# A change to a kernel

A Trainium2 kernel in raw Bass for eight cores. Each change is traced through the code before it is run; then its result is given, and at the end why.

## The inputs

From the reference program:

~~~python
kernel_name = 'mk_sandwich_d1_jaxref_1024_717a54'
~~~

The reference program's inputs, by name, type and shape, before any split over the cores:

~~~text
L0_attn_x: float32 [8, 4096, 1024]
L0_attn_norm1_w: float32 [1024]
L0_attn_norm1_b: float32 [1024]
L0_attn_gate_w: float32 [1024, 2048]
L0_attn_gate_b: float32 [2048]
L0_attn_state_w: float32 [1024, 1024]
L0_attn_state_b: float32 [1024]
L0_attn_out_w: float32 [1024, 1024]
L0_attn_out_b: float32 [1024]
L0_attn_norm2_w: float32 [1024]
L0_attn_norm2_b: float32 [1024]
L0_attn_mlp_w1: float32 [1024, 4096]
L0_attn_mlp_b1: float32 [4096]
L0_attn_mlp_w2: float32 [4096, 1024]
L0_attn_mlp_b2: float32 [1024]
L0_ffn_router_w: float32 [1024, 8]
L0_ffn_router_b: float32 [8]
L0_ffn_sw1: float32 [1024, 2048]
L0_ffn_sb1: float32 [2048]
L0_ffn_sw2: float32 [2048, 1024]
L0_ffn_sb2: float32 [1024]
L0_ffn_rw1: float32 [8, 1024, 2048]
L0_ffn_rb1: float32 [8, 2048]
L0_ffn_rw2: float32 [8, 2048, 1024]
L0_ffn_rb2: float32 [8, 1024]
~~~

## The kernel

This version passes the check below. Parts that the changes do not touch are left out, as marked.

~~~python
import numpy as np
from contextlib import ExitStack
import concourse.bass as bass
import concourse.mybir as mybir
from concourse.bass_utils import run_bass_kernel_spmd
F32 = mybir.dt.float32
BF16 = mybir.dt.bfloat16
I32 = mybir.dt.int32
AF = mybir.ActivationFunctionType
ALU = mybir.AluOpType
AX = mybir.AxisListType
D = 1024
DC = 8
TT = 512
TC = 4
HM = 4096
HF = 2048
NE = 8
# ... lines 19 to 24 stand in the diff
    man += [("mlp_w2", kq * 1024, fh * 512) for fh in range(2) for kq in range(4)]
    return man
def _ring_order(NT):
    order = [("out", 0, nh) for nh in range(2)]
    for t in range(NT):
        order += [("mlp1", t, q) for q in range(8)]
        if t + 1 < NT:
            order += [("out", t + 1, nh) for nh in range(2)]
        order += [("mlp2", t, i) for i in range(8)]
    return order
def build(S):
# ... lines 36 to 42 stand in the diff
    dy = nc.dram_tensor("y", [S, D], F32, kind="ExternalOutput")
    dw = {}
    for nm, shp in [
        ("gate_w", [D, 2 * D]), ("state_w", [D, D]), ("out_w", [D, D]),
        ("mlp_w1", [D, HM]), ("mlp_w2", [HM, D]),
        ("sw1", [D, HF]), ("sw2", [HF, D]), ("router_w", [D, NE]),
        ("rw1", [NE, D, HF]), ("rw2", [NE, HF, D]),
        ("state_b", [128, D]), ("out_b", [1, D]),
        ("mlp_b2", [1, D]), ("router_b", [1, NE]),
        ("sb2", [1, D]), ("rb2", [1, NE * D]),
        ("state_b_c", [128, 8]), ("gate_b_c", [128, 16]), ("mlp_b1_c", [128, 32]),
        ("sb1_c", [128, 16]), ("rb1_r", [NE * 128, 16]),
        ("n1w_c", [128, 8]), ("n1b_c", [128, 8]), ("n2w_c", [128, 8]), ("n2b_c", [128, 8]),
    ]:
        dw[nm] = nc.dram_tensor(nm, shp, F32, kind="ExternalInput")
    d_id = nc.dram_tensor("ident_f32", [128, 128], F32, kind="ExternalInput")
    d_bconst = nc.dram_tensor("bconst", [128, 512], BF16, kind="ExternalInput")
    d_slot0 = nc.dram_tensor("slot0", [NSL, 2], I32, kind="ExternalInput")
    d_pairs = nc.dram_tensor("pairs", [128, 4 * NCH], I32, kind="ExternalInput")
    d_iota = nc.dram_tensor("iotas", [128, 64], F32, kind="ExternalInput")
    man = _ring_pieces()
    ring = _ring_order(NT)
    RIDX = {k: g for g, k in enumerate(ring)}
    NPIECE = len(man)
    wcache = nc.dram_tensor("wcache", [NPIECE, 128, 4096], BF16, kind="Internal")
    ec1 = [nc.dram_tensor(f"ec1{h}", [NE * 128, 8192], BF16, kind="Internal") for h in "ab"]
    ec2 = [nc.dram_tensor(f"ec2{h}", [NE * 128, 8192], BF16, kind="Internal") for h in "ab"]
    sc1 = nc.dram_tensor("sc1", [128, 8 * HF], BF16, kind="Internal")
    sc2 = nc.dram_tensor("sc2", [128, 16 * D], BF16, kind="Internal")
    yd = nc.dram_tensor("yd", [NT, 128, 4096], BF16, kind="Internal")
    x1d = nc.dram_tensor("x1d", [S, D], F32, kind="Internal")
    xtd = nc.dram_tensor("xtd", [NT, 128, 4096], BF16, kind="Internal")
    xnd = nc.dram_tensor("xnd", [S, D], BF16, kind="Internal")
    sld = nc.dram_tensor("sld", [NSL, 2], I32, kind="Internal")
    ysd = nc.dram_tensor("ysd", [2 * S + NSL, D], F32, kind="Internal")
    ctx = ExitStack()
    sb = lambda n, s, d=F32: ctx.enter_context(nc.sbuf_tensor(n, s, d))
# ... lines 80 to 83 left out
    iotas = sb("iotas_s", [128, 64])
    IO_E, IO_E4, IO_P, IO_J = 0, 8, 16, 20
    rowsb = sb("rowsb", [1, 2048 + 16], BF16)
    rb2all = sb("rb2all", [NE + 1, 1024], BF16)
    w2kT = sb("w2kT", [NE + 1, S], BF16)
# ... lines 89 to 117 left out
    ridx = sb("ridx", [128, 2 * NCH], I32)
    wts = sb("wts", [128, 2 * NCH])
    cnt = sb("cnt", [128, 8])
    cnti = sb("cnti", [128, 8], I32)
# ... lines 122 to 131 stand in the diff
    pairs = sb("pairs_s", [128, 4 * NCH], I32)
    A0 = (nc.sbuf_base + 31) // 32 * 32
    K = 1024
    at = lambda n, off, s, d=F32: nc.alloc_sbuf_tensor_at(n, s, d, offset=A0 + off * K)
# ... lines 136 to 145 left out
    Bys = [at(f"Bys{i}", 152 + 8 * i, [128, 4096], BF16) for i in range(2)]
# ... lines 147 to 149 left out
    RS = [at(f"RS{i}", 8 * i if i < 4 else 112, [128, 4096], BF16) for i in range(NR)]
    H1 = [at("H1a", 32, [128, 8192], BF16), at("H1b", 136, [128, 8192], BF16)]
    M = [at("M0", 48, [128, 4096]), at("M1", 64, [128, 4096])]
    XB = at("XB", 96, [128, 4096])
    x2T = at("x2T", 120, [128, 4096], BF16)
# ... lines 155 to 162 stand in the diff
           [at("EW2ba", 80, [128, 8192], BF16), at("EW2bb", 96, [128, 8192], BF16)]]
    XG = [at(f"XG{i}", 128 + 2 * i, [128, D], BF16) for i in range(4)]
    OF = [at(f"OF{i}", 136 + 4 * i, [128, D]) for i in range(3)]
    RB = [at(f"RB{i}", 148 + i, [128, 16]) for i in range(2)]
    HE = [at(f"HE{i}", 152 + 8 * i, [128, 16 * GT], BF16) for i in range(2)]
    XT = [at(f"XT{i}", 168 + 4 * i, [128, 8 * GT], BF16) for i in range(2)]
    SW2 = at("SW2", 0, [128, 16 * D], BF16)
    SW1 = at("SW1", 48, [128, 8 * HF], BF16)
    HS = [at("HS0", 32, [128, 8192], BF16), at("HS1", 112, [128, 8192], BF16)]
    AC = [at(f"AC{i}", 80 + 4 * i, [128, D]) for i in range(4)]
    XR = [at(f"XR{i}", 96 + 4 * i, [128, D]) for i in range(3)]
    GA = [at(f"GA{i}", o, [128, D]) for i, o in enumerate((108, 128, 132, 136, 140, 144, 168, 172))]
    XL = [at("XL0", 160, [128, 4096], BF16), at("XL1", 152, [128, 4096], BF16)]
    h1 = lambda c, o0, o1: H1[c // 16][:, (c % 16) * 512 + o0:(c % 16) * 512 + o1]
# ... lines 177 to 190 stand in the diff
    sm = {n: ctx.enter_context(nc.semaphore(n)) for n in names}
# ... lines 192 to 199 stand in the diff
    on = lambda ap: bass.IndirectOffsetOnAxis(ap=ap, axis=0)
    kcn = lambda d, r0_, c0, n: d[r0_:r0_ + 1024, c0:c0 + n].rearrange("(c p) n -> p c n", p=128)
    PNO = {"out": 0, "mlp1": 2, "mlp2": 10}
    def piece_used(g):
        kind, t, i = ring[g]
        if kind == "out":
            return sm["p_out"], 8 * t + 4 * i + 4
        if kind == "mlp1":
            return sm["p_h1"], 32 * t + 4 * i + 4
# ... lines 209 to 215 stand in the diff
    convs += [(sc1.ap().rearrange("p (c n) -> p c n", n=HF)[:, :, h * 1024:(h + 1) * 1024],
               kcn(dw["sw1"].ap(), 0, h * 1024, 1024)) for h in range(2)]
    convs += [(sc2.ap().rearrange("p (c n) -> p c n", n=D)[:, h * 8:(h + 1) * 8, :],
               kcn(dw["sw2"].ap(), h * 1024, 0, 1024)) for h in range(2)]
    NCONV = len(convs)
    def sync_program(q):
        q.dma_start(fold(X0[0]), rows_t(dx, 0)).then_inc(c_x[0], 16)
        q.dma_start(ident[:, :], d_id.ap()).then_inc(sm["c_qb"], 16)
        for c0, name, n in cols:
            q.dma_start(colsb[:, c0:c0 + n], dw[name].ap()).then_inc(sm["c_qb"], 16)
# ... lines 226 to 241 stand in the diff
                q.wait_ge(sm["p_gate"], 16 * NT)
            elif g == NR - 1:
                q.wait_ge(sm["p_delta"], NT)
# ... lines 245 to 266 stand in the diff
                q.wait_ge(sm["p_sh"], 16 * (t - 1))
            q.dma_start(XL[t % 2][:, :], xtd.ap()[t]).then_inc(sm[f"c_xl{t % 2}"], 16)
        def load_rows(n):
            if n >= 4:
                q.wait_ge(sm["v_acc2"], 2 * (n - 4) + 2)
            for i in range(2):
                s = (2 * n + i) % 8
                q.dma_start(GA[s][:, :], ysd.ap()[i * S + n * 128:i * S + (n + 1) * 128, :]).then_inc(sm[f"c_ga{s}"], 16)
        def load_rest(n):
            if n >= 3:
# ... lines 277 to 282 stand in the diff
        q.wait_ge(sm["p_e1"], 16 * NG)
        q.dma_start(SW2[:, :], sc2.ap()).then_inc(sm["c_sw2"], 16)
        for n in range(3):
            load_rest(n)
        q.wait_ge(sm["p_e2"], 4 * NG)
        load_tile(1)
        for i in range(3):
            q.wait_ge(sm[f"c_of{i}"], 16 * (2 * NG // 3))
# ... lines 291 to 300 left out
                q.dma_start(chunk(dy, n), AC[tc][:, :]).then_inc(sm[f"c_y{tc}"], 16)
                if n + 3 < NCH:
                    load_rest(n + 3)
# ... lines 304 to 309 stand in the diff
            g.dma_start(gw3[:, :, i * 512:(i + 1) * 512],
                        kcn(dw["gate_w"].ap(), 0, i * 512, 512)).then_inc(sm[f"c_g{i}"], 16)
        for i in range(2):
            g.dma_start(st3[:, :, i * 512:(i + 1) * 512],
                        kcn(dw["state_w"].ap(), 0, i * 512, 512)).then_inc(sm[f"c_s{i}"], 16)
        g.wait_ge(sm["v_one"], 1)
        g.dma_start(rowsb[:, 0:1024], dw["out_b"].ap()).then_inc(sm["c_qgb"], 16)
        g.dma_start(rowsb[:, 1024:2048], dw["mlp_b2"].ap()).then_inc(sm["c_qgb"], 16)
        g.dma_start(rowsb[:, 2048:2048 + NE], dw["router_b"].ap()).then_inc(sm["c_qgb"], 16)
        g.dma_start(rb2all[0:NE, :],
                    dw["rb2"].ap()[0:1, :].rearrange("o (e f) -> (o e) f", f=D)).then_inc(sm["c_qgb"], 16)
        g.dma_start(rb2all[NE:NE + 1, :], dw["sb2"].ap()).then_inc(sm["c_qgb"], 16)
# ... lines 322 to 333 stand in the diff
                    src, k0, n0 = man[i]
# ... lines 335 to 371 stand in the diff
                for i in range(2):
                    k = i * NCH + n
# ... lines 374 to 392 stand in the diff
            for h in range(2):
                k = 2 * j + h
                g.indirect_dma_start(out=pt[:, 2 * k:2 * k + 2], out_offset=None, in_=sld.ap(),
                                     in_offset=on(oidx[:, h * NG + j:h * NG + j + 1])).then_inc(sm[f"c_pt{j % 3}"], 16)
        def load_x(j):
            par = j % 2
# ... lines 399 to 401 left out
            for h in range(2):
                k = 2 * j + h
                g.indirect_dma_start(out=XG[2 * par + h][:, :], out_offset=None, in_=xnd.ap(),
                                     in_offset=on(pt[:, 2 * k + 1:2 * k + 2])).then_inc(sm[f"c_xg{par}"], 16)
        def load_bias(j):
# ... lines 407 to 440 stand in the diff
            if j + 2 < NG:
                load_x(j + 2)
# ... lines 443 to 453 stand in the diff
            g = RIDX[(kind, t, i)]
            pe.wait_ge(sm[f"c_r{g % NR}"], 16 * (g // NR + 1))
            return RS[g % NR]
        def tr1(t, fc):
            if fc >= 4:
                pe.wait_ge(sm["a_xnf"], 8 * t + fc - 4 + 1)
            elif t >= 1:
                pe.wait_ge(sm["a_gg"], 8 * (t - 1) + 4 + fc + 1)
            for tcj in range(TC):
                ins = pe.transpose(BK(fc % 4)[:, tcj * 128:(tcj + 1) * 128],
                                   Ftn[:, tcj * 1024 + fc * 128: tcj * 1024 + (fc + 1) * 128], ident[:, :])
            ins.then_inc(sm["p_tr1"], 1)
        def gate(t):
            pe.wait_ge(sm["v_xnb"], 8 * (t + 1))
            for half in range(2):
                for fo in range(8):
                    if t == 0 and fo % 4 == 0:
                        pe.wait_ge(sm[f"c_g{2 * half + fo // 4}"], 16)
                    if half == 1 and fo < 4:
                        pe.wait_ge(sm["v_xg"], 8 * t + 4 + fo + 1)
                    elif half == 0 and fo >= 4:
                        pe.wait_ge(sm["v_xg"], 8 * t + fo - 4 + 1)
                    elif half == 1:
                        pe.wait_ge(sm["a_gg"], 8 * t + fo - 4 + 1)
                    for kc in range(DC):
                        c0 = kc * 2048 + half * 1024 + fo * 128
                        ins = pe.matmul(BK(fo % 4), GW[:, c0:c0 + 128], Bxn[:, kc * 512:(kc + 1) * 512],
                                        start=(kc == 0), stop=(kc == DC - 1))
                    ins.then_inc(sm["p_gate"], 1)
        def delta(t):
# ... lines 484 to 487 left out
            for kc in range(DC):
                ins = pe.matmul(BK(7), wbar[:, kc * 128:(kc + 1) * 128], Bxn[:, kc * 512:(kc + 1) * 512],
                                start=(kc == 0), stop=(kc == DC - 1))
            ins.then_inc(sm["p_delta"], 1)
        def state(t, fo):
            if t == 0 and fo % 4 == 0:
                pe.wait_ge(sm[f"c_s{fo // 4}"], 16)
            if fo == 0:
                pe.wait_ge(sm["v_xg"], 8 * (t + 1))
                pe.wait_ge(sm["a_gg"], 8 * (t + 1))
            for which in range(2):
# ... lines 499 to 504 left out
                for kc in range(DC):
                    c0 = kc * 1024 + fo * 128
# ... lines 507 to 510 left out
        def out(t):
            pe.wait_ge(sm[f"c_yl{t % 2}"], 16 * (t // 2 + 1))
            for nh in range(2):
                ws = piece("out", t, nh)
                for tc in range(TC):
# ... lines 516 to 529 left out
                    pe.matmul(BK(2 + n % 2), ones_b, rowsb[0:1, nh * 512:(nh + 1) * 512],
                              start=False, stop=True).then_inc(sm["p_out"], 1)
        def tr2(t):
# ... lines 533 to 535 left out
            for fc in range(DC):
                if fc >= 3:
                    pe.wait_ge(sm["a_x2"], 8 * t + fc - 3 + 1)
# ... lines 539 to 542 left out
        def mlp1(t, q):
# ... lines 544 to 546 left out
            for fl in range(4):
                hc = 4 * q + fl
                if hc >= 2:
                    pe.wait_ge(sm["a_h1"], 32 * t + hc - 2 + 1)
# ... lines 551 to 553 left out
                ins.then_inc(sm["p_h1"], 1)
        def mlp2(t, fh):
            if fh == 0:
                pe.wait_ge(sm["a_h1"], 32 * (t + 1))
                if t >= 1:
                    pe.wait_ge(sm["v_fin"], 4 * t)
# ... lines 560 to 571 left out
        def tr3(t):
            pe.wait_ge(sm["v_tn4"], t + 1)
# ... lines 574 to 580 left out
        def router(t):
            pe.wait_ge(sm["v_fin"], 4 * (t + 1))
# ... lines 583 to 606 left out
        pe.wait_ge(sm["c_qb"], NQB)
        pe.wait_ge(sm["v_tn"], 1)
        for fc in range(DC):
            tr1(0, fc)
        for t in range(NT):
# ... lines 612 to 614 left out
            if more:
                pe.wait_ge(sm["v_tn"], t + 2)
                for fc in range(4):
                    tr1(t + 1, fc)
            for fo in range(8):
# ... lines 620 to 623 left out
                if not more and fo == 3:
                    pe.wait_ge(sm["c_qgb"], NQGB)
                    out(0)
        tr2(0)
        for t in range(NT):
# ... lines 629 to 633 left out
            mlp1(t, 6)
            if t >= 1:
                router(t - 1)
            mlp1(t, 7)
# ... lines 638 to 653 left out
    def tensor_experts(pe):
        def transposed(j):
            par = j % 2
            pe.wait_ge(sm[f"c_xg{par}"], 32 * (j // 2 + 1))
            if j >= 2:
                pe.wait_ge(sm["p_e1"], 16 * (j - 1))
            for q in range(2):
                if j >= 1:
                    pe.wait_ge(sm["a_he"], 16 * (j - 1) + 13 + q)
                for kk in range(4):
                    for h in range(2):
                        ins = pe.transpose(BKB(q)[:, kk * GT + h * 128:kk * GT + (h + 1) * 128],
                                           XG[2 * par + h][:, (4 * q + kk) * 128:(4 * q + kk + 1) * 128], identb)
                ins.then_inc(sm["p_xt"], 1)
        pe.wait_ge(sm["a_wt"], NT)
        transposed(0)
        for j in range(NG):
            par = j % 2
# ... lines 672 to 681 stand in the diff
                    pe.wait_ge(sm["a_he"], 16 * (j - 1) + 12 + hc + 1)
                w = EW1[par][hc // 8]
                for kc in range(DC):
                    o = kc * 1024 + (hc % 8) * 128
                    ins = pe.matmul(BK(hc % 4)[:, 0:GT], w[:, o:o + 128],
                                    XT[par][:, kc * GT:(kc + 1) * GT], start=(kc == 0), stop=(kc == DC - 1))
                ins.then_inc(sm["p_e1"], 1)
            if j + 1 < NG:
# ... lines 690 to 699 stand in the diff
                        pe.wait_ge(sm["v_of"], 4 * (j - 1) + n + 1)
                    for k in range(8):
                        kl = 8 * h + k
                        ins = pe.matmul(BK(4 + n), HE[par][:, kl * GT + tc * 128:kl * GT + (tc + 1) * 128],
                                        EW2[par][h][:, k * D + fh * 512:k * D + (fh + 1) * 512],
# ... lines 705 to 709 left out
    def tensor_shared(pe):
        def first(t):
            pe.wait_ge(sm[f"c_xl{t % 2}"], 16 * (t // 2 + 1))
            for hc in range(16):
                if 16 * t + hc >= 4:
                    pe.wait_ge(sm["a_sh"], 16 * t + hc - 4 + 1)
                for kc in range(DC):
                    ins = pe.matmul(BK(hc % 4), SW1[:, kc * HF + hc * 128:kc * HF + (hc + 1) * 128],
                                    XL[t % 2][:, kc * 512:(kc + 1) * 512], start=(kc == 0), stop=(kc == DC - 1))
                ins.then_inc(sm["p_sh"], 1)
        pe.wait_ge(sm["c_sw1"], 16)
        pe.wait_ge(sm["a_he"], 16 * NG)
        first(0)
        pe.wait_ge(sm["c_sw2"], 16)
        pe.wait_ge(sm["v_of"], 4 * NG)
        for t in range(NT):
            if t + 1 < NT:
                first(t + 1)
            pe.wait_ge(sm["a_sh"], 16 * (t + 1))
            for tc in range(TC):
                for fh in range(2):
# ... lines 731 to 734 left out
                    for kl in range(16):
                        pe.matmul(BK(bk), HS[t % 2][:, kl * 512 + tc * 128:kl * 512 + (tc + 1) * 128],
                                  SW2[:, kl * D + fh * 512:kl * D + (fh + 1) * 512], start=(kl == 0), stop=False)
                    pe.matmul(BK(bk), w2kT[:, t * TT + tc * 128:t * TT + (tc + 1) * 128],
                              rb2all[:, fh * 512:(fh + 1) * 512], start=False, stop=True).then_inc(sm["p_sw2"], 1)
    def scalar_program(s):
        def xnf(t, fc):
            s.wait_ge(sm["p_tr1"], 8 * t + fc + 1)
            s.activation(XNF[:, fc * 512:(fc + 1) * 512], BK(fc % 4), AF.Identity,
                         scale=colsb[:, CB_N1W + fc:CB_N1W + fc + 1],
                         bias=colsb[:, CB_N1B + fc:CB_N1B + fc + 1]).then_inc(sm["a_xnf"], 1)
        def to_x2(t):
            for fc in range(DC):
                s.wait_ge(sm["p_tr2"], 8 * t + fc + 1)
                s.activation(x2T[:, fc * 512:(fc + 1) * 512], BK(fc % 3), AF.Identity,
                             scale=colsb[:, CB_N2W + fc:CB_N2W + fc + 1],
                             bias=colsb[:, CB_N2B + fc:CB_N2B + fc + 1]).then_inc(sm["a_x2"], 1)
# ... lines 752 to 757 left out
        s.wait_ge(sm["c_qb"], NQB)
        s.wait_ge(sm["v_one"], 1)
        for fc in range(DC):
            xnf(0, fc)
        for t in range(NT):
# ... lines 763 to 773 left out
            else:
                s.wait_ge(sm["v_scan"], 8 * t)
# ... lines 776 to 780 left out
            if t + 1 < NT:
                s.wait_ge(sm["v_xg"], 8 * (t + 1))
# ... lines 783 to 785 left out
        for t in range(NT):
            for hc in range(32):
                if t == 0 and hc == 16:
                    s.wait_ge(sm["v_scan"], 8 * NT)
                s.wait_ge(sm["p_h1"], 32 * t + hc + 1)
                s.activation(h1(hc, 0, 512), BK(hc % 2), AF.Gelu,
                             bias=colsb[:, CB_MLP1 + hc:CB_MLP1 + hc + 1]).then_inc(sm["a_h1"], 1)
# ... lines 793 to 800 left out
        for j in range(NG):
            par = j % 2
            s.wait_ge(sm[f"c_rb{par}"], 16 * (j // 2 + 1))
            if j >= 2:
                s.wait_ge(sm["p_e2"], 4 * (j - 1))
            for hc in range(16):
                s.wait_ge(sm["p_e1"], 16 * j + hc + 1)
                s.activation(HE[par][:, hc * GT:(hc + 1) * GT], BK(hc % 4)[:, 0:GT], AF.Gelu,
                             bias=RB[par][:, hc:hc + 1]).then_inc(sm["a_he"], 1)
        for t in range(NT):
            for hc in range(16):
                s.wait_ge(sm["p_sh"], 16 * t + hc + 1)
                if hc == 0 and t < 2:
                    s.wait_ge(sm["p_e2"], 4 * NG)
                elif hc == 0:
                    s.wait_ge(sm["p_sw2"], 8 * (t - 1))
                s.activation(HS[t % 2][:, hc * 512:(hc + 1) * 512], BK(hc % 4), AF.Gelu,
                             bias=colsb[:, CB_SB1 + hc:CB_SB1 + hc + 1]).then_inc(sm["a_sh"], 1)
    def vector_program(v):
# ... lines 820 to 850 left out
        def stats0(t):
            c0, q0 = TC * t, 4 * (t % 2)
# ... lines 853 to 864 left out
        def normed0(t):
            if t >= 1:
                v.wait_ge(sm["p_tr1"], 8 * t)
            normed(Ftn, X0[t % 2], cols4(mean0, TC * t), cols4(r01, 4 * (t % 2))).then_inc(sm["v_tn"], 1)
        def to_bf16(t, fc):
            v.wait_ge(sm["a_xnf"], 8 * t + fc + 1)
            v.tensor_copy(Bxn[:, fc * 512:(fc + 1) * 512], XNF[:, fc * 512:(fc + 1) * 512]).then_inc(sm["v_xnb"], 1)
        def residual(t):
            v.wait_ge(sm[f"c_m{t % 2}"], 16 * (t // 2 + 1))
            normed(M[t % 2], M[t % 2], cols4(mean0, TC * t), cols4(r0, TC * t))
            v.drain()
        def after_out(t):
            m = M[t % 2]
            for n in range(8):
                nh, tc = n // 4, n % 4
                o = tc * 1024 + nh * 512
                v.wait_ge(sm["p_out"], 8 * t + n + 1)
                v.tensor_tensor(m[:, o:o + 512], BK(2 + n % 2), m[:, o:o + 512], ALU.add).then_inc(sm["v_mid"], 1)
# ... lines 883 to 892 left out
        def after_mlp(t, fh):
            m = M[t % 2]
            for tc in range(TC):
                o = tc * 1024 + fh * 512
                v.wait_ge(sm["p_mlp"], 8 * t + 4 * fh + tc + 1)
                v.tensor_tensor(m[:, o:o + 512], BK(4 + tc), m[:, o:o + 512], ALU.add).then_inc(sm["v_bout"], 1)
# ... lines 899 to 903 left out
        def leave(t):
            m = M[t % 2]
            aggregate(stx, mvx)
            newton(rr[:, :], mvx[:, 1:8:2], 4)
            normed(m, m, cols4(mvx, 0, 2), cols4(rr, 0))
            v.drain()
            v.wait_ge(sm["c_xb"], 16 * (t + 1))
            for tc in range(TC):
                ins = v.tensor_tensor(XB[:, tc * 1024:(tc + 1) * 1024], XB[:, tc * 1024:(tc + 1) * 1024],
                                      m[:, tc * 1024:(tc + 1) * 1024], ALU.add)
            ins.then_inc(sm["v_x1"], 1)
            v.drain()
            stats(XB, sta, mva)
            newton(rr[:, :], mva[:, 1:8:2], 4)
            if t >= 1:
                v.wait_ge(sm["c_xn"], 16 * t)
                v.wait_ge(sm["p_tr3"], 4 * t)
            normed(tn4, XB, cols4(mva, 0, 2), cols4(rr, 0)).then_inc(sm["v_tn4"], 1)
            if t >= 1:
                v.wait_ge(sm["c_xt"], 16 * t)
                v.wait_ge(sm["p_rt"], t)
            for i in range(4):
                v.wait_ge(sm["p_tr3"], 4 * t + i + 1)
                v.tensor_copy(xT[:, i * 1024:(i + 1) * 1024], BKB(4 + i)).then_inc(sm["v_fin"], 1)
            v.drain()
# ... lines 929 to 932 left out
        v.drain()
        v.engine_nop().then_inc(sm["v_one"], 1)
        stats0(0)
# ... lines 936 to 952 stand in the diff
                normed0(t + 1)
            for fo in range(8):
                v.wait_ge(sm["a_silu"], 8 * t + fo + 1)
                v.tensor_tensor(Bxg[:, fo * 512:(fo + 1) * 512], BK(fo % 4),
                                XNF[:, fo * 512:(fo + 1) * 512], ALU.mult).then_inc(sm["v_xg"], 1)
            if t == 0:
# ... lines 959 to 963 left out
                v.tensor_tensor(wbarf[:, 0:8], wbarf[:, 0:8], wbarf[:, 8:16], ALU.add)
                v.drain()
                v.tensor_scalar(wbarf[:, 0:8], wbarf[:, 0:8], 1.0 / D, None, ALU.mult)
                v.drain()
                v.tensor_copy(wbar[:, :].rearrange("p (c n) -> p c n", n=128),
                              wbarf[:, 0:8].unsqueeze(2).to_broadcast([128, 8, 128])).then_inc(sm["v_wbar"], 1)
# ... lines 970 to 973 left out
            for fo in range(8):
                if fo == 0:
                    v.wait_ge(sm["a_ds"], t + 1)
                    if t >= 2:
                        v.wait_ge(sm[f"c_ys{par}"], 16 * (t // 2))
# ... lines 979 to 982 left out
                v.scalar_tensor_tensor(UR[fo % 2][:, :], BK(4 + (2 * fo) % 4), bias, drep[:, :],
                                       ALU.add, ALU.mult).then_inc(sm["v_u"], 1)
                v.wait_ge(sm["p_state"], 16 * t + 2 * fo + 2)
                v.drain()
                v.scalar_tensor_tensor(DR[fo % 2][:, :], BK(4 + (2 * fo + 1) % 4), bias, UR[fo % 2][:, :],
                                       ALU.add, ALU.mult).then_inc(sm["v_dbu"], 1)
# ... lines 989 to 994 left out
                v.tensor_tensor_scan(Bys[par][:, fo * 512:(fo + 1) * 512], darep[:, :], DR[fo % 2][:, :], init,
                                     ALU.mult, ALU.add).then_inc(sm["v_scan"], 1)
# ... lines 997 to 1023 left out
    def vector_routing(v):
# ... lines 1025 to 1044 left out
        def routed(t):
# ... lines 1046 to 1052 left out
            v.tensor_tensor(g3(px), g3(px), per_c(smr, 8), ALU.mult)
            v.drain()
            first_of_max(px, w1c, tmp, oh1)
            v.scalar_tensor_tensor(px[:, :], oh1[:, :], -2.0, px[:, :], ALU.mult, ALU.add)
            v.drain()
            first_of_max(px, w2c, tmp, oh2)
            v.tensor_tensor(mb[:, :], oh1[:, :], oh2[:, :], ALU.add).then_inc(sm["v_mb"], 1)
            if t >= 1:
                v.wait_ge(sm["p_wt"], t)
            v.tensor_tensor(g3(w2k), g3(oh1), w1c.unsqueeze(2).to_broadcast([128, TC, NE]), ALU.mult)
            v.tensor_tensor(g3(tmp), g3(oh2), w2c.unsqueeze(2).to_broadcast([128, TC, NE]), ALU.mult)
            v.drain()
            v.tensor_tensor(w2k[:, :], w2k[:, :], tmp[:, :], ALU.add).then_inc(sm["v_w2k"], 1)
        def ranked(t):
            v.wait_ge(sm["p_rank"], t + 1)
            v.drain()
            v.tensor_tensor(g3(tmp), BK(3)[:, 0:32].rearrange("p (c e) -> p c e", e=NE), per_e(runb, 0), ALU.add)
            v.drain()
            v.tensor_tensor(runb[:, :], BK(3)[:, 32:40], runb[:, :], ALU.add)
            v.tensor_tensor(oh1[:, :], oh1[:, :], tmp[:, :], ALU.mult)
            v.tensor_tensor(oh2[:, :], oh2[:, :], tmp[:, :], ALU.mult)
            v.drain()
            v.reduce_sum(smr[:, 16:20], g3(oh1), axis=AX.X)
            v.reduce_sum(smr[:, 20:24], g3(oh2), axis=AX.X)
            v.drain()
            v.tensor_copy(ridx[:, TC * t:TC * t + TC], smr[:, 16:20])
# ... lines 1079 to 1088 stand in the diff
        v.tensor_scalar(cnti[:, :], cnt[:, :], float(GT - 1), None, ALU.add)
# ... lines 1090 to 1100 stand in the diff
        v.drain()
        v.reduce_sum(tS[:, :], j3(t4), axis=AX.X)
# ... lines 1103 to 1116 stand in the diff
        def transposed(j):
            par = j % 2
            for q in range(2):
                v.wait_ge(sm["p_xt"], 2 * j + q + 1)
                v.tensor_copy(XT[par][:, q * 4 * GT:(q + 1) * 4 * GT], BKB(q)).then_inc(sm["v_xt"], 1)
        v.wait_ge(sm["c_xn"], 16 * NT)
        v.wait_ge(sm["c_xt"], 16 * NT)
        transposed(0)
        for j in range(NG):
            if j + 1 < NG:
# ... lines 1127 to 1134 left out
    def vector_shared(v, newton):
        for n in range(NCH):
# ... lines 1137 to 1143 left out
            for fh in range(2):
                o = slice(fh * 512, (fh + 1) * 512)
                v.wait_ge(sm["p_sw2"], 2 * n + fh + 1)
                v.scalar_tensor_tensor(ac[:, o], GA[s1][:, o], wts[:, n:n + 1], BK(4 + (2 * n + fh) % 4),
                                       ALU.mult, ALU.add).then_inc(sm["v_acc1"], 1)
                v.drain()
                v.scalar_tensor_tensor(ac[:, o], GA[s2][:, o], wts[:, NCH + n:NCH + n + 1], ac[:, o],
                                       ALU.mult, ALU.add).then_inc(sm["v_acc2"], 1)
# ... lines 1152 to 1160 left out
            v.tensor_tensor(ac[:, :], ac[:, :], XR[n % 3][:, :], ALU.add).then_inc(sm["v_out"], 1)
# ... lines 1162 to 1179 left out
def make_inputs(full, b, S):
    import ml_dtypes
    f = full
    NG = (2 * S) // GT + NE - 1
# ... lines 1184 to 1192 left out
    iotas = np.zeros((128, 64), np.float32)
# ... lines 1194 to 1198 left out
    im = {
# ... lines 1200 to 1204 left out
        "state_b": np.tile(f["L0_attn_state_b"].reshape(1, D), (128, 1)),
# ... lines 1206 to 1223 left out
def kernel(**inputs):
    S = inputs["L0_attn_x"].shape[1]
# ... lines 1226 to 1231 left out
~~~

## The check

Each version is built for the chip and then run in the instruction-level simulator with its race detector on. The run must end, and the outputs must be finite and agree with the reference within bounds. A version can fail by a data race, a semaphore race, a deadlock, NaN or inf, wrong values, a read of memory that it has not written, or a refusal by the build. The simulator fills memory that was never written with NaN and refuses most reads of bytes that still belong to an earlier tile.

## Change 1, to the kernel above

~~~diff
--- before.py
+++ after.py
@@ -19,6 +19,7 @@
 EPS = 1e-5
 GT = 256
 NR = 5
+FAR = 1 << 20
 def _ring_pieces():
     man = [("out_w", 0, nh * 512) for nh in range(2)]
     man += [("mlp_w1", 0, q * 512) for q in range(8)]
@@ -36,7 +37,6 @@
     NT = S // TT
     NCH = S // 128
     NG = (2 * S) // GT + NE - 1
-    NX = NG - NE
     NSL = NE * S + NG * GT
     nc = bass.Bass("TRN2", target_bir_lowering=False)
     dx = nc.dram_tensor("x", [S, D], F32, kind="ExternalInput")
@@ -122,10 +122,10 @@
     ntl = sb("ntl", [128, 8])
     cum = sb("cum", [128, 8])
     one8 = sb("one8", [128, 8])
-    tE = sb("tE", [128, NX])
-    tS = sb("tS", [128, NX])
-    tN = sb("tN", [128, NX])
-    tB = sb("tB", [128, NX])
+    tE = sb("tE", [128, NG])
+    tS = sb("tS", [128, NG])
+    tN = sb("tN", [128, NG])
+    tB = sb("tB", [128, NG])
     widx = sb("widx", [128, NG], I32)
     oidx = sb("oidx", [128, 2 * NG], I32)
     pt = sb("pt", [128, 4 * NG], I32)
@@ -155,8 +155,8 @@
     xT = at("xT", 128, [128, 4096], BF16)
     ysL = [at(f"ysL{i}", 152 + 8 * i, [128, 4096], BF16) for i in range(2)]
     tn4 = at("tn4", 168, [128, 4096], BF16)
-    t3 = at("t3", 152, [128, NX * 8])
-    t4 = at("t4", 153, [128, NX * 8])
+    t3 = at("t3", 152, [128, NG * 8])
+    t4 = at("t4", 154, [128, NG * 8])
     EW1 = [[at("EW1aa", 0, [128, 8192], BF16), at("EW1ab", 16, [128, 8192], BF16)],
            [at("EW1ba", 48, [128, 8192], BF16), at("EW1bb", 64, [128, 8192], BF16)]]
     EW2 = [[at("EW2aa", 32, [128, 8192], BF16), at("EW2ab", 112, [128, 8192], BF16)],
@@ -177,14 +177,15 @@
     psum = ctx.enter_context(nc.psum_tensor("pall", [128, 4096], F32))
     BK = lambda i: psum[:, 512 * i:512 * (i + 1)]
     BKB = lambda i: psum[:, 512 * i:512 * (i + 1)].bitcast(BF16)
-    names = """c_qb c_qgb c_sl0 c_g0 c_g1 c_g2 c_g3 c_s0 c_s1 c_x0 c_x1l c_ys0 c_ys1 c_ysl
-        c_rc c_r0 c_r1 c_r2 c_r3 c_r4 c_m0 c_m1 c_xb c_yl0 c_yl1 c_x1 c_xn c_xt c_conv c_sca
+    names = """c_qb c_qgb c_sl0 c_g0 c_g1 c_g2 c_g3 c_s0 c_s1 c_x0 c_x1l c_ys0 c_ys1
+        c_rc c_r0 c_r1 c_r2 c_r3 c_r4 c_m0 c_m1 c_xb c_yl0 c_yl1 c_x1 c_xn c_xt c_sca c_sb
+        c_cv0 c_cv1 c_cv2 c_cv3 c_cv4 c_cv5 c_cv6 c_cv7 c_cv8
         p_tr1 p_gate p_delta p_state p_out p_tr2 p_h1 p_m2k p_mlp p_tr3 p_rt p_rank p_wt
         a_xnf a_silu a_gg a_ds a_da a_x2 a_h1 a_exp a_wt
         v_bbar v_wbar v_tn v_xnb v_xg v_u v_dbu v_scan v_mid v_tn2 v_bout v_x1 v_tn4 v_fin
         v_sub v_mb v_w2k v_idx v_one v_tab0 v_tab
         c_pt0 c_pt1 c_pt2 c_xg0 c_xg1 c_w10a c_w10b c_w11a c_w11b c_w20a c_w20b c_w21a c_w21b
-        c_f10a c_f10b c_f11a c_f11b c_f20a c_f20b c_f21a c_f21b
+        c_f1a c_f1b c_f2a c_f2b
         c_rb0 c_rb1 c_of0 c_of1 c_of2 p_xt p_e1 p_e2a p_e2 v_xt a_he v_of
         c_sw1 c_sw2 c_xl0 c_xl1 c_ga0 c_ga1 c_ga2 c_ga3 c_ga4 c_ga5 c_ga6 c_ga7 c_xr0 c_xr1 c_xr2
         c_y0 c_y1 c_y2 c_y3 p_sh p_sw2 a_sh v_acc1 v_acc2 v_out""".split()
@@ -192,8 +193,8 @@
     c_x = [sm["c_x0"], sm["c_x1l"]]
     c_w1 = [[sm[f"c_w1{par}{h}"] for h in "ab"] for par in range(2)]
     c_w2 = [[sm[f"c_w2{par}{h}"] for h in "ab"] for par in range(2)]
-    c_f1 = [[sm[f"c_f1{par}{h}"] for h in "ab"] for par in range(2)]
-    c_f2 = [[sm[f"c_f2{par}{h}"] for h in "ab"] for par in range(2)]
+    c_f1 = [sm[f"c_f1{h}"] for h in "ab"]
+    c_f2 = [sm[f"c_f2{h}"] for h in "ab"]
     rows_t = lambda d, t: d.ap()[t * TT:(t + 1) * TT, :].rearrange("(tc p) f -> p tc f", p=128)
     fold = lambda buf: buf[:, :].rearrange("p (tc f) -> p tc f", f=D)
     chunk = lambda d, c: d.ap()[c * 128:(c + 1) * 128, :]
@@ -209,7 +210,7 @@
         return sm["p_m2k"], 8 * t + i + 1
     cols = [(CB_STATE, "state_b_c", 8), (CB_GATE, "gate_b_c", 16), (CB_MLP1, "mlp_b1_c", 32), (CB_SB1, "sb1_c", 16),
             (CB_N1W, "n1w_c", 8), (CB_N1B, "n1b_c", 8), (CB_N2W, "n2w_c", 8), (CB_N2B, "n2b_c", 8)]
-    NQB, NQGB = 16 * (5 + len(cols)), 16 * 6
+    NQB, NQGB = 16 * (4 + len(cols)), 16 * 6
     convs = [(ec[h].ap()[e * 128:(e + 1) * 128, :].rearrange("p (c n) -> p c n", n=1024),
               kcn(dw["rw1"].ap()[e], 0, h * 1024, 1024) if ec is ec1 else kcn(dw["rw2"].ap()[e], h * 1024, 0, 1024))
              for e in range(NE) for ec in (ec1, ec2) for h in range(2)]
@@ -226,16 +227,23 @@
         q.dma_start(bconst[:, :], d_bconst.ap()).then_inc(sm["c_qb"], 16)
         q.dma_start(pairs[:, :], d_pairs.ap()).then_inc(sm["c_qb"], 16)
         q.dma_start(iotas[:, :], d_iota.ap()).then_inc(sm["c_qb"], 16)
-        q.dma_start(Bys[0][:, 0:2 * D].bitcast(F32), dw["state_b"].ap()).then_inc(sm["c_qb"], 16)
+        q.wait_ge(sm["v_tn"], 1)
         q.dma_start(fold(X0[1]), rows_t(dx, 1)).then_inc(c_x[1], 16)
+        q.dma_start(Bys[0][:, 0:2 * D].bitcast(F32), dw["state_b"].ap()).then_inc(sm["c_sb"], 16)
         q.dma_start(sld.ap(), d_slot0.ap()).then_inc(sm["c_sl0"], 16)
         for t in range(NT):
             if t + 2 < NT:
                 q.wait_ge(sm["v_tn"], t + 1)
                 q.dma_start(fold(X0[t % 2]), rows_t(dx, t + 2)).then_inc(c_x[t % 2], 16)
+            else:
+                q.wait_ge(sm["v_tn"], t + 1)
+                q.dma_start(fold(M[t % 2]), rows_t(dx, t % 2)).then_inc(sm[f"c_m{t % 2}"], 16)
             if t >= 1:
                 q.wait_ge(sm["v_scan"], 8 * t)
                 q.dma_start(yd.ap()[t - 1], Bys[(t - 1) % 2][:, :]).then_inc(sm[f"c_ys{(t - 1) % 2}"], 16)
+        q.wait_ge(sm["c_ys0"], 16 * (NT // 2))
+        q.wait_ge(sm["v_xg"], 8 * (NT - 1) + 1)
+        q.dma_start(ysL[0][:, :], yd.ap()[0]).then_inc(sm["c_yl0"], 16)
         q.wait_ge(sm["c_rc"], 16 * NPIECE)
         for g, (kind, t, i) in enumerate(ring):
             if g == 0:
@@ -245,22 +253,51 @@
             if g >= NR:
                 q.wait_ge(*piece_used(g - NR))
             q.dma_start(RS[g % NR][:, :], wcache.ap()[PNO[kind] + i]).then_inc(sm[f"c_r{g % NR}"], 16)
+            if g == NR - 1:
+                q.wait_ge(sm["v_xg"], 8 * NT)
+                q.dma_start(fold(XB), rows_t(dx, 0)).then_inc(sm["c_xb"], 16)
+            elif g == NR + 1:
+                q.wait_ge(sm["v_scan"], 8 * NT)
+                q.dma_start(yd.ap()[NT - 1], Bys[1][:, :]).then_inc(sm["c_ys1"], 16)
+                q.wait_ge(sm["c_ys1"], 16 * (NT // 2))
+                q.dma_start(ysL[1][:, :], yd.ap()[1]).then_inc(sm["c_yl1"], 16)
+            if g >= NR:
+                moves(q, *ring[g - NR])
         sync_last(q)
+    def moves(q, kind, t, i):
+        if kind == "out" and i == 1 and t >= 1 and t + 1 < NT:
+            q.wait_ge(sm["p_out"], 8 * t + 8)
+            q.dma_start(ysL[(t + 1) % 2][:, :], yd.ap()[t + 1]).then_inc(sm[f"c_yl{(t + 1) % 2}"], 16)
+        if kind == "mlp1" and t >= 1 and i == 2:
+            leave_x1(q, t - 1)
+        if kind == "mlp1" and t >= 1 and i == 4:
+            leave_norm(q, t - 1)
+        if kind == "mlp1" and t >= 1 and i == 7:
+            leave_xt(q, t - 1)
+    def leave_x1(q, t):
+        q.wait_ge(sm["v_x1"], t + 1)
+        q.dma_start(rows_t(x1d, t), fold(XB)).then_inc(sm["c_x1"], 16)
+        if t + 2 < NT:
+            q.dma_start(fold(M[t % 2]), rows_t(dx, t + 2)).then_inc(sm[f"c_m{t % 2}"], 16)
+    def leave_norm(q, t):
+        q.wait_ge(sm["v_tn4"], t + 1)
+        q.dma_start(rows_t(xnd, t), fold(tn4)).then_inc(sm["c_xn"], 16)
+        if t + 1 < NT:
+            q.wait_ge(sm["c_x1"], 16 * (t + 1))
+            q.dma_start(fold(XB), rows_t(dx, t + 1)).then_inc(sm["c_xb"], 16)
+    def leave_xt(q, t):
+        q.wait_ge(sm["v_fin"], 4 * (t + 1))
+        q.dma_start(xtd.ap()[t], xT[:, :]).then_inc(sm["c_xt"], 16)
     def sync_last(q):
-        first = lambda ec, e, h: ec[h].ap()[e * 128:(e + 1) * 128, :]
-        q.wait_ge(sm["c_conv"], 16 * NCONV)
+        q.wait_ge(sm["c_cv0"], 64)
         q.wait_ge(sm["p_mlp"], 8 * NT)
         for h in range(2):
-            q.dma_start(EW1[0][h][:, :], first(ec1, 0, h)).then_inc(c_f1[0][h], 16)
+            q.dma_start(EW1[0][h][:, :], ec1[h].ap()[0:128, :]).then_inc(c_f1[h], 16)
         for h in range(2):
-            q.dma_start(EW2[0][h][:, :], first(ec2, 0, h)).then_inc(c_f2[0][h], 16)
-        q.wait_ge(sm["v_x1"], NT)
-        for h in range(2):
-            q.dma_start(EW1[1][h][:, :], first(ec1, 1, h)).then_inc(c_f1[1][h], 16)
-        q.wait_ge(sm["v_tn4"], NT)
-        q.wait_ge(sm["c_x1"], 16 * NT)
-        for h in range(2):
-            q.dma_start(EW2[1][h][:, :], first(ec2, 1, h)).then_inc(c_f2[1][h], 16)
+            q.dma_start(EW2[0][h][:, :], ec2[h].ap()[0:128, :]).then_inc(c_f2[h], 16)
+        leave_x1(q, NT - 1)
+        leave_norm(q, NT - 1)
+        leave_xt(q, NT - 1)
         q.wait_ge(sm["c_xt"], 16 * NT)
         def load_tile(t):
             if t >= 2:
@@ -277,6 +314,7 @@
                 q.wait_ge(sm["v_out"], n - 3 + 1)
             q.dma_start(XR[n % 3][:, :], chunk(x1d, n)).then_inc(sm[f"c_xr{n % 3}"], 16)
         q.wait_ge(sm["p_e1"], 16 * (NG - 1))
+        q.wait_ge(sm["c_cv8"], 64)
         q.dma_start(SW1[:, :], sc1.ap()).then_inc(sm["c_sw1"], 16)
         q.wait_ge(sm["p_e2"], 4 * (NG - 1))
         load_tile(0)
@@ -304,6 +342,9 @@
         for tc in range(TC):
             q.wait_ge(sm[f"c_y{tc}"], 16 * NT)
     def gpsimd_program(g):
+        def cast(i):
+            dst, source = convs[i]
+            g.dma_start(dst, source).then_inc(sm[f"c_cv{i // 4}"], 16)
         gw3 = GW[:, :].rearrange("p (c n) -> p c n", n=2048)
         st3 = STW[:, :].rearrange("p (c n) -> p c n", n=1024)
         for i in range(4):
@@ -322,12 +363,7 @@
         g.dma_start(routw[:, :].rearrange("p (c j) -> p c j", j=NE),
                     dw["router_w"].ap().rearrange("(c p) j -> p c j", p=128),
                     allow_slow_non_contiguous=True).then_inc(sm["c_qgb"], 16)
-        done = 0
-        def cast_until(n):
-            for dst, source in convs[done:n]:
-                g.dma_start(dst, source).then_inc(sm["c_conv"], 16)
-            return n
-        for t in range(NT):
+        for t in range(NT - 1):
             g.wait_ge(sm["p_state"], 16 * t + 1)
             if t < 2:
                 for i in range(9 * t, 9 * t + 9):
@@ -335,37 +371,10 @@
                     g.dma_start(wcache.ap()[i].rearrange("p (c n) -> p c n", n=512),
                                 kcn(dw[src].ap(), k0, n0, 512)).then_inc(sm["c_rc"], 16)
             else:
-                done = cast_until(4 * (t - 1))
-            if t == NT - 2:
-                g.wait_ge(sm["v_tn"], NT - 1)
-                g.dma_start(fold(M[0]), rows_t(dx, 0)).then_inc(sm["c_m0"], 16)
-            if t == NT - 1:
-                g.wait_ge(sm["v_tn"], NT)
-                g.dma_start(fold(M[1]), rows_t(dx, 1)).then_inc(sm["c_m1"], 16)
-                g.wait_ge(sm["c_ys0"], 16 * (NT // 2))
-                g.wait_ge(sm["v_xg"], 8 * (NT - 1) + 1)
-                g.dma_start(ysL[0][:, :], yd.ap()[0]).then_inc(sm["c_yl0"], 16)
-                g.wait_ge(sm["v_xg"], 8 * NT)
-                g.dma_start(fold(XB), rows_t(dx, 0)).then_inc(sm["c_xb"], 16)
-        g.wait_ge(sm["v_scan"], 8 * NT)
-        g.dma_start(yd.ap()[NT - 1], Bys[1][:, :]).then_inc(sm["c_ysl"], 16)
-        g.wait_ge(sm["c_ysl"], 16)
-        g.wait_ge(sm["c_ys1"], 16 * (NT // 2 - 1))
-        g.dma_start(ysL[1][:, :], yd.ap()[1]).then_inc(sm["c_yl1"], 16)
+                for i in range(3 * (t - 2), 3 * (t - 1)):
+                    cast(i)
         g.wait_ge(sm["c_sl0"], 16)
         g.wait_ge(sm["c_qb"], NQB)
-        def leave(t):
-            g.wait_ge(sm["v_x1"], t + 1)
-            g.dma_start(rows_t(x1d, t), fold(XB)).then_inc(sm["c_x1"], 16)
-            if t + 2 < NT:
-                g.dma_start(fold(M[t % 2]), rows_t(dx, t + 2)).then_inc(sm[f"c_m{t % 2}"], 16)
-            g.wait_ge(sm["v_tn4"], t + 1)
-            g.dma_start(rows_t(xnd, t), fold(tn4)).then_inc(sm["c_xn"], 16)
-            if t + 1 < NT:
-                g.wait_ge(sm["c_x1"], 16 * (t + 1))
-                g.dma_start(fold(XB), rows_t(dx, t + 1)).then_inc(sm["c_xb"], 16)
-            g.wait_ge(sm["v_fin"], 4 * (t + 1))
-            g.dma_start(xtd.ap()[t], xT[:, :]).then_inc(sm["c_xt"], 16)
         def scatter_ids(t):
             g.wait_ge(sm["v_idx"], t + 1)
             for n in range(TC * t, TC * t + TC):
@@ -374,19 +383,16 @@
                     g.indirect_dma_start(out=sld.ap(), out_offset=on(ridx[:, k:k + 1]),
                                          in_=pairs[:, 2 * k:2 * k + 2], in_offset=None).then_inc(sm["c_sca"], 16)
         for t in range(NT):
-            if 1 <= t < NT - 1:
-                g.wait_ge(sm["p_out"], 8 * t + 8)
-                g.dma_start(ysL[(t + 1) % 2][:, :], yd.ap()[t + 1]).then_inc(sm[f"c_yl{(t + 1) % 2}"], 16)
-            if t >= 1:
-                leave(t - 1)
-            if t < 6:
-                done = cast_until(min(NCONV, done + 2))
+            g.wait_ge(sm["p_h1"], 32 * t + 16)
+            cast(15 + t)
+            if t == 0:
+                cast(23)
             if t >= 1:
                 scatter_ids(t - 1)
-        leave(NT - 1)
         scatter_ids(NT - 1)
-        gpsimd_experts(g)
-    def gpsimd_experts(g):
+        gpsimd_experts(g, cast)
+    def gpsimd_experts(g, cast):
+        bound = g.to_reg(NE * 128 - 1)
         g.wait_ge(sm["c_sca"], 16 * 8 * NT)
         g.wait_ge(sm["v_tab0"], 1)
         def load_pairs(j):
@@ -407,34 +413,53 @@
             if j >= 2:
                 g.wait_ge(sm["a_he"], 16 * (j - 1))
             g.indirect_dma_start(out=RB[j % 2][:, :], out_offset=None, in_=dw["rb1_r"].ap(),
-                                 in_offset=on(widx[:, j:j + 1])).then_inc(sm[f"c_rb{j % 2}"], 16)
+                                 in_offset=on(widx[:, j:j + 1]),
+                                 bounds_check=bound, oob_is_err=False).then_inc(sm[f"c_rb{j % 2}"], 16)
         def load_first(j, h):
-            g.wait_ge(sm["p_e1"], 16 * (j - 2) + 8 * (h + 1))
+            if j >= 2:
+                g.wait_ge(sm["p_e1"], 16 * (j - 2) + 8 * (h + 1))
+            else:
+                g.wait_ge(sm["v_x1"], NT)
             g.indirect_dma_start(out=EW1[j % 2][h][:, :], out_offset=None, in_=ec1[h].ap(),
-                                 in_offset=on(widx[:, j:j + 1])).then_inc(c_w1[j % 2][h], 16)
+                                 in_offset=on(widx[:, j:j + 1]),
+                                 bounds_check=bound, oob_is_err=False).then_inc(c_w1[j % 2][h], 16)
         def load_second(j, h):
-            if h == 0:
+            if j < 2:
+                g.wait_ge(sm["v_tn4"], NT)
+                g.wait_ge(sm["c_x1"], 16 * NT)
+            elif h == 0:
                 g.wait_ge(sm["p_e2a"], j - 1)
             else:
                 g.wait_ge(sm["p_e2"], 4 * (j - 1))
             g.indirect_dma_start(out=EW2[j % 2][h][:, :], out_offset=None, in_=ec2[h].ap(),
-                                 in_offset=on(widx[:, j:j + 1])).then_inc(c_w2[j % 2][h], 16)
+                                 in_offset=on(widx[:, j:j + 1]),
+                                 bounds_check=bound, oob_is_err=False).then_inc(c_w2[j % 2][h], 16)
         def store_rows(j):
             for tc in range(2):
                 n = 2 * j + tc
                 g.wait_ge(sm["v_of"], 2 * n + 2)
                 g.indirect_dma_start(out=ysd.ap(), out_offset=on(pt[:, 4 * j + 2 * tc:4 * j + 2 * tc + 1]),
                                      in_=OF[n % 3][:, :], in_offset=None).then_inc(sm[f"c_of{n % 3}"], 16)
+        def casts_ready(j):
+            if j < NE - 1:
+                g.wait_ge(sm[f"c_cv{j}"], 64)
+            elif j == S // GT:
+                g.wait_ge(sm[f"c_cv{NE - 1}"], 64)
         load_pairs(0)
         g.wait_ge(sm["c_xn"], 16 * NT)
         load_x(0)
         load_bias(0)
+        g.wait_ge(sm["v_tab"], 1)
         load_pairs(1)
         load_pairs(2)
+        casts_ready(0)
+        casts_ready(1)
         load_x(1)
         load_bias(1)
-        g.wait_ge(sm["v_tab"], 1)
-        g.wait_ge(sm["c_conv"], 16 * NCONV)
+        load_first(1, 0)
+        load_first(1, 1)
+        load_second(1, 0)
+        load_second(1, 1)
         for j in range(NG):
             if j + 3 < NG:
                 load_pairs(j + 3)
@@ -443,11 +468,14 @@
             if j >= 1:
                 store_rows(j - 1)
             if j + 2 < NG:
+                casts_ready(j + 2)
                 load_first(j + 2, 0)
                 load_first(j + 2, 1)
                 load_bias(j + 2)
                 load_second(j + 2, 0)
                 load_second(j + 2, 1)
+            if 24 + j < NCONV:
+                cast(24 + j)
         store_rows(NG - 1)
     def tensor_program(pe):
         def piece(kind, t, i):
@@ -672,10 +700,10 @@
             pe.wait_ge(sm["v_xt"], 2 * (j + 1))
             for hc in range(16):
                 if hc % 8 == 0:
-                    if j < 2:
-                        pe.wait_ge(c_f1[par][hc // 8], 16)
+                    if j == 0:
+                        pe.wait_ge(c_f1[hc // 8], 16)
                     else:
-                        pe.wait_ge(c_w1[par][hc // 8], 16 * (j // 2))
+                        pe.wait_ge(c_w1[par][hc // 8], 16 * ((j + 1) // 2))
                 if hc >= 4:
                     pe.wait_ge(sm["a_he"], 16 * j + hc - 4 + 1)
                 elif j >= 1:
@@ -690,10 +718,10 @@
                 transposed(j + 1)
             for h in range(2):
                 pe.wait_ge(sm["a_he"], 16 * j + 8 * (h + 1))
-                if j < 2:
-                    pe.wait_ge(c_f2[par][h], 16)
+                if j == 0:
+                    pe.wait_ge(c_f2[h], 16)
                 else:
-                    pe.wait_ge(c_w2[par][h], 16 * (j // 2))
+                    pe.wait_ge(c_w2[par][h], 16 * ((j + 1) // 2))
                 for n in range(4):
                     tc, fh = n // 2, n % 2
                     if j >= 1 and h == 0:
@@ -936,17 +964,17 @@
         normed0(0)
         v.wait_ge(sm["c_qb"], NQB)
         v.tensor_copy(runb[:, :], iotas[:, IO_E4:IO_E4 + 8])
+        for fc in range(DC):
+            to_bf16(0, fc)
+        v.wait_ge(sm["c_sb"], 16)
         v.reduce_sum(bbar[:, :], Bys[0][:, 0:2 * D].bitcast(F32), axis=AX.X)
-        v.tensor_scalar(widx[:, 0:NE], iotas[:, IO_J:IO_J + NE], 128.0, iotas[:, IO_P:IO_P + 1], ALU.mult, ALU.add)
+        v.tensor_copy(widx[:, 0:1], iotas[:, IO_P:IO_P + 1])
         for h in range(2):
-            v.tensor_scalar(oidx[:, h * NG:h * NG + NE], iotas[:, IO_E4:IO_E4 + NE],
-                            iotas[:, IO_P + h:IO_P + h + 1], None, ALU.add)
+            v.tensor_copy(oidx[:, h * NG:h * NG + 1], iotas[:, IO_P + h:IO_P + h + 1])
         v.drain()
         v.engine_nop().then_inc(sm["v_tab0"], 1)
         v.tensor_scalar(bbar[:, :], bbar[:, :], 1.0 / D, None, ALU.mult).then_inc(sm["v_bbar"], 1)
         stats0(1)
-        for fc in range(DC):
-            to_bf16(0, fc)
         for t in range(NT):
             par = t % 2
             if t + 1 < NT:
@@ -1079,10 +1107,10 @@
             v.tensor_copy(ridx[:, NCH + TC * t:NCH + TC * t + TC], smr[:, 20:24]).then_inc(sm["v_idx"], 1)
         return logits_max, routed, ranked
     def vector_tables(v):
-        by_j = lambda buf: buf[:, IO_J:IO_J + NX].unsqueeze(2).to_broadcast([128, NX, NE])
-        by_e = lambda buf: buf[:, 0:NE].unsqueeze(1).to_broadcast([128, NX, NE])
+        by_j = lambda buf, c0: buf[:, c0:c0 + NG].unsqueeze(2).to_broadcast([128, NG, NE])
+        by_e = lambda buf: buf[:, 0:NE].unsqueeze(1).to_broadcast([128, NG, NE])
         j3 = lambda buf: buf[:, :].rearrange("p (j e) -> p j e", e=NE)
-        ioj = iotas[:, IO_J:IO_J + NX]
+        ioj = iotas[:, IO_J:IO_J + NG]
         v.drain()
         v.tensor_tensor(cnt[:, :], runb[:, :], iotas[:, IO_E4:IO_E4 + NE], ALU.subtract)
         v.drain()
@@ -1090,11 +1118,11 @@
         v.drain()
         v.tensor_scalar(cnti[:, :], cnti[:, :], 8, None, ALU.logical_shift_right)
         v.drain()
-        v.tensor_scalar(ntl[:, :], cnti[:, :], -1.0, 0.0, ALU.add, ALU.max)
+        v.tensor_scalar(ntl[:, :], cnti[:, :], 1.0, None, ALU.max)
         v.drain()
         v.tensor_tensor_scan(cum[:, :], one8[:, :], ntl[:, :], 0.0, ALU.mult, ALU.add)
         v.drain()
-        v.tensor_tensor(j3(t3), by_j(iotas), by_e(cum), ALU.is_ge)
+        v.tensor_tensor(j3(t3), by_j(iotas, IO_J), by_e(cum), ALU.is_ge)
         v.drain()
         v.reduce_sum(tE[:, :], j3(t3), axis=AX.X)
         v.tensor_tensor(j3(t4), j3(t3), by_e(ntl), ALU.mult)
@@ -1103,14 +1131,17 @@
         v.tensor_scalar(tN[:, :], tE[:, :], float(NE - 1), 128.0, ALU.min, ALU.mult)
         v.drain()
         v.tensor_tensor(tS[:, :], ioj, tS[:, :], ALU.subtract)
-        v.tensor_scalar(widx[:, NE:NG], tN[:, :], iotas[:, IO_P:IO_P + 1], None, ALU.add)
-        v.drain()
-        v.tensor_scalar(tS[:, :], tS[:, :], float(GT), float(GT), ALU.mult, ALU.add)
-        v.drain()
+        v.tensor_tensor(tB[:, 2:NG], tN[:, 2:NG], tN[:, 0:NG - 2], ALU.is_equal)
+        v.drain()
+        v.scalar_tensor_tensor(tN[:, 2:NG], tB[:, 2:NG], float(FAR), tN[:, 2:NG], ALU.mult, ALU.add)
+        v.tensor_scalar(tS[:, :], tS[:, :], float(GT), None, ALU.mult)
+        v.drain()
+        v.tensor_scalar(widx[:, 1:NG], tN[:, 1:NG], iotas[:, IO_P:IO_P + 1], None, ALU.add)
         v.scalar_tensor_tensor(tB[:, :], tE[:, :], float(S), tS[:, :], ALU.mult, ALU.add)
         v.drain()
         for h in range(2):
-            v.tensor_scalar(oidx[:, h * NG + NE:(h + 1) * NG], tB[:, :], iotas[:, IO_P + h:IO_P + h + 1], None, ALU.add)
+            v.tensor_scalar(oidx[:, h * NG + 1:(h + 1) * NG], tB[:, 1:NG], iotas[:, IO_P + h:IO_P + h + 1],
+                            None, ALU.add)
         v.drain()
         v.engine_nop().then_inc(sm["v_tab"], 1)
     def vector_experts(v):
~~~

### Trace

1. Hunks in order.
- `FAR`; `NX` goes; `tE/tS/tN/tB` grow to NG columns and `t3/t4` to NG * 8, t4 moves to 154.
- Semaphores: `c_ysl` and `c_conv` go; `c_sb`, `c_cv0..8` and four `c_f*` stand in.
- `NQB` drops 16.
- Sync takes the M loads, last yd store, ysL and XB loads, and x1d/xnd/xtd stores (`moves`, `leave_*`).
- `sync_last` loads only expert 0.
- GpSimd spreads the casts, adds `bounds_check`, loads tile 1 by index, adds `casts_ready`.
- PE waits on `c_f*` only for j = 0.
- Vector moves `to_bf16(0)` ahead of the state_b reduction; tables now cover every tile, with repeated experts sent out of bounds.

2. Sizes. `convs` has 32+4 = 36 entries. First loop: `range(3*(t-2), 3*(t-1))` for t = 2..NT-2 must reach 14, so NT = 8, S = 4096, NG = 39. Second loop gives `cast(15+t)` = 15..22, plus 23. Third gives 24..35 at j = 0..11. Each cast runs once, four per `c_cv`, and each wait is for the full 64. The counts hold.

3. Does any tile read an expert before its cast? Each expert has at least one tile, so tile j has expert at most j, and `casts_ready(j)` waits on `c_cv{j}` for j < 7. Expert 7 is waited for only at j = 16. One expert holds at most 4096 of 8192 pairs, since the two choices are distinct, so experts 0..6 fill at least 16 tiles and expert 7 starts no earlier. Cast 31 is issued at j = 7, the wait comes at j = 14. `c_cv6` (24..27, j = 0..3) is waited for at j = 4.

4. Tables. `ntl = max(ceil,1)`, total at most 39. `tB = tE*S + (j-start)*GT`; past the last tile tE = 8 gives rows from NE*S, within NSL. Columns 20..58 of iotas lie inside 64; how they are filled is left out. t3 takes 39*8*4 = 1248 bytes, 152 to 153.22, below t4 at 154. `tB[:,2:NG]` compares unmodified `tN` after a drain; the FAR addition follows another drain; widx follows a third. At j = 4 with one expert in 0, 2 and 4, both 2 and 4 are skipped, and EW1[0], EW2[0] and RB[0] keep it. Index 2^20 exceeds `bound` 1023. Tile 1 is never altered. Nothing writes those buffers between two tiles of one parity except their own loads.

5. PE counts: j = 1 waits 16*((1+1)//2) = 16, j = 2 waits 16 on parity 0, j = 3 waits 32, j = 38 waits 16*19. Parity 0 has loads j = 2..38, 19 of them. They agree.

6. Startup. Could `v_tn` before X0[1] block? `normed0(0)` needs only c_x0 and precedes vector's `c_qb` wait; sync issues all twelve c_qb loads first (4+8 = 12, matching NQB). `to_bf16(0)` needs a_xnf, which needs c_qb, v_one and p_tr1. `reduce_sum` of Bys[0] follows `c_sb`. No cycle.

7. Sync's first loop: t = 6 waits v_tn 7 then loads M0, t = 7 waits v_tn 8 then loads M1, the same conditions as before. c_ys0 receives 4 increments; c_ys1 receives 3 plus the last store, so the wait for 64 is exact. The ring: g = 4 waits v_xg 64; g = 6 waits p_out 8, then v_scan 64. `out(0)` needs pieces 0 and 1, c_yl0 and c_m0, all issued earlier. `leave_x1(t-1)` at mlp1(t,2) waits v_x1 = t, which needs the XB load issued at mlp1(t-1,4). `leave_norm` and `leave_xt` follow in the order in which vector produces. The printed lines show no cycle.

8. Does sync read x1d of tile 7 before its store lands? `sync_last` no longer waits c_x1 = 128. GpSimd waits it in `load_second(1,·)`, PE waits c_w2 from that, and sync waits p_e1 before `load_rest`. It is ordered through that chain. EW1[1] over M waits v_x1; EW2[1] over XB waits v_tn4 and c_x1.

9. The other buffers under the expert stage. `xT` is at 128, 8 KiB, bytes 128..136. `XG[i]` is at 128+2i, four of 2 KiB, the same range. The last reader by DMA is now `q.dma_start(xtd.ap()[t], xT[:, :])` in `leave_xt(q, NT-1)`, on the sync queue, counted by c_xt to 128. The writer is `load_x(0)` into XG[0], XG[1] on GpSimd. What does GpSimd wait for between? `c_sca`, `v_tab0`, then `c_xn` = 128, then `load_x(0)`. In `leave_*` the xnd store that feeds c_xn is issued before the xtd store, so c_xn says nothing of c_xt.

10. Could another chain carry c_xt = 128 to GpSimd? `v_idx` = 8 follows routing of tile 7, which follows v_fin: that orders vector's writes and PE's reads of xT, not the DMA's read. Vector's own `c_xt` wait inside `leave(7)` is for 112. Vector waits 128 only before `transposed(0)`, after v_tab, and `transposed(0)` itself needs the XG data. Sync's own wait for c_xt increments nothing that GpSimd sees before `load_x(0)`. Among the printed waits, `load_x(1)` into XG[2], XG[3] adds only v_tab and the casts.

11. Did the old order cover it? The xtd store was issued on GpSimd's own queue ahead of `load_x`. The Trainium skill's DMA page says that within one engine's queue a later descriptor's completion implies that earlier ones have finished reading, which favours write-after-read on one queue; across engines and queues it names only the completion semaphore. Moving the store to sync removes that. Three lines of `load_x` are left out; the printed waits beside the call name c_xn alone.

12. By time the store is likely long finished, since scatter and pair loads lie between, so values would probably be right; the fault is a missing order that a race detector reports. Nothing before it looks certain to fail: tables, casts and counts hold. The forecast is a data race on bytes 128..136 between the sync store of xT and the GpSimd gather into XG. The doubt is the hidden lines of `load_x`.

Verdict before the run: it fails with a data race (chance of passing: 30 in 100).

### Result

The version failed with a data race.

~~~text
RaceCondition: Single-core race (core 0)
WRITE(XG0_86) without proper synchronization with prior op READ(xT_72) that updates c_xt to 128, but this WRITE only waited on c_xt >= 112. Both are SDMA packets (numbered per (queue, engine) ring, over the whole run, in the order their producers registered them): prior is packets on HWDGE queue of SP (qSPDynamicHW) engines 0,1,2,3,4,5,6,7,8,9,10,11,12,13,14,15 (#225 on engine 0); current is packets on SWDGE queue 0 (qPoolDynamic) engines 0,1,2,3,4,5,6,7,8,9,10,11,12,13,14,15 (#120 on engine 0): different DMA queues, and nothing but a waited semaphore orders packets across queues. Remedy: wait [cut]
Prior Instruction I-550 :  SP DMACopy out=[dt.bfloat16@xtd_set+3670016:[[4096, 128], [1, 4096]]] in=[dt.bfloat16@xT_72_set:[[4096, 128], [1, 4096]]] queue=qSPDynamicHW mode=Copy oob_is_err=True cce_op=AluOpType.bypass single_packet=False ant_dge_precooked=True  update:S[c_xt]+=16
Current Instruction I-1018 :  PL DMACopy out=[dt.bfloat16@XG0_86_set:[[1024, 128], [1, 1024]]] in=[dt.bfloat16@xnd_set:[[1024, 4096], [1, 1024]], dt.int32@pt_set+1:[[156, 128], [1, 1]], R[Pool_last_index]] queue=qPoolDynamic mode=Copy oob_is_err=True cce_op=AluOpType.bypass single_packet=False ant_dge_precooked=False  update:S[c_xg0]+=16
~~~

## Trying a fix

Steps 9 to 11 found it: I-550, Sync's `xtd` store, reads `xT`; I-1018, the Pool gather, writes `XG0` on another queue, knowing only `c_xt >= 112` instead of 128. The message's remedy is cut. One GpSimd wait for 128 before `load_x(0)` covers all four `XG` buffers.

~~~diff
--- before.py
+++ after.py
@@ -448,4 +448,5 @@
         load_pairs(0)
         g.wait_ge(sm["c_xn"], 16 * NT)
+        g.wait_ge(sm["c_xt"], 16 * NT)
         load_x(0)
         load_bias(0)
~~~

The wait for all eight `xtd` stores stands ahead of every `XG` gather on GpSimd, so each read of `xT` has ended. Sync can issue the last store once `v_fin` is 64, which needs nothing from the expert stage, so no cycle appears. The other expert overlays have printed waits. What remains is risk in code that the run had not reached: the late casts beside gathers from `ec1` and `ec2`, and the skipped gathers. Chance of passing: 83 in 100.

The patched version passed the check.

The run confirms that the wait for 128 closes the race and that nothing later in the code fails the check; the patched version was not run on a chip. The patch cures the fault. It gives up one overlap: `load_x(0)` and the Pool work behind it stand until the last `xtd` store has landed. The forecast's "once `v_fin` is 64" is false: `leave_xt(q, NT - 1)` waits for 4 * 8 = 32.

## Why change 1 failed

The deciding rule is in the message: only a waited semaphore orders packets on different DMA queues. Within one ring, that is one queue of one DMA engine, a later packet's write comes after an earlier packet's read; nothing is ordered across engines. Before the change these lines rested on that order: `leave(NT - 1)` issued the store on GpSimd, ahead of the last scatters, and `g.wait_ge(sm["c_sca"], 16 * 8 * NT)` waited for those in full ahead of `load_x(0)`. On a chip the fault is real too: the gather could overwrite `xT` before it is stored and spoil `xtd` (not run).

The trace in hindsight. The forecast was right. Steps 9 and 10 decided it: the shared bytes 128..136, `c_xn` counting a different store, and vector's wait of 112.

Step 7 is false at its first trip. "the XB load issued at mlp1(t-1,4)" fails for t = 1, because `moves` needs `t >= 1`; that load comes from `if g == NR - 1`. No cycle follows from this. Its "the same conditions as before" holds for the `v_tn` counts only: the old M0 and M1 loads also stood behind `g.wait_ge(sm["p_state"], 16 * t + 1)`.

Steps 11 and 12 left the hidden lines of `load_x` open; the message settles that nothing there waits for 128. Step 12's "values would probably be right" is a guess that no run shows. The trace named no second fault, and the patched version, which adds only the missing wait, passed.

To carry over. To carry over is a check: when a DMA that reads an SBUF buffer moves to another issuing queue, find the next writer of those bytes, under any name at the same offset, and, unless the order within the rings of the new queue covers the pair, check that it is ordered after that DMA's full count, for example by its own wait or through a chain of waits on other engines; the semaphore of a different store, issued earlier, does not cover it.
